# A change to a kernel

A Trainium2 kernel in raw Bass. Each change is traced through the code before it is run; then its result is given, and at the end why.

## The inputs

The reference program's inputs, by name, type and shape:

~~~text
x: float32 [64, 128, 128]
adj: float32 [64, 128, 128]
L0_gnn_W: float32 [128, 128]
L0_gnn_b: float32 [128]
L1_gnn_W1: float32 [128, 64]
L1_gnn_b1: float32 [128]
L1_gnn_W2: float32 [128, 128]
L1_gnn_b2: float32 [128]
L1_gnn_Wa: float32 [128, 128]
L1_gnn_Wd1: float32 [128, 128]
L1_gnn_bd1: float32 [128]
L1_gnn_Wd2: float32 [128, 128]
L1_gnn_bd2: float32 [128]
L2_gnn_W1: float32 [128, 128]
L2_gnn_b1: float32 [128]
L2_gnn_W2: float32 [128, 128]
L2_gnn_b2: float32 [128]
L2_gnn_W_ih: float32 [384, 128]
L2_gnn_W_hh: float32 [384, 128]
L2_gnn_b_ih: float32 [384]
L2_gnn_b_hh: float32 [384]
L3_gnn_W: float32 [256, 128]
L3_gnn_b: float32 [128]
~~~

## The kernel

This version passes the check below. Parts that the changes do not touch are left out, as marked.

~~~python
from contextlib import ExitStack
import numpy as np
import concourse.bass as bass
from concourse import mybir
F32 = mybir.dt.float32
BF16 = mybir.dt.bfloat16
I32 = mybir.dt.int32
ALU = mybir.AluOpType
ACT = mybir.ActivationFunctionType
AX = mybir.AxisListType
B, N, D = 64, 128, 128
NG = 64
# ... lines 13 to 21 stand in the diff
STEPS = G * UNROLL
NO_SLOT = 200.0
CUTOFF = 5.0
WIDTH = np.float32(CUTOFF) / np.float32(NG - 1)
COEFF = float(np.float32(-0.5) / (WIDTH * WIDTH))
LN2 = float(np.log(2.0))
SOFT_MAX = 20.0
EXP_MAX = float(np.exp(SOFT_MAX))
LN_EPS = 1e-5
# ... lines 31 to 36 stand in the diff
def active(h, n):
    return not isinstance(h, int) or 0 <= h < n
def group_steps(eng, body, depth, head=6):
# ... lines 40 to 46 left out
def chunk_steps(eng, step, depth):
    for k in range(UNROLL):
        step(0, k, k)
    with eng.Fori(1, G) as m:
        for k in range(UNROLL):
            step(m, k, m * UNROLL + k)
    for k in range(depth):
        step(G, k, STEPS + k)
def graph_steps(eng, body, depth):
    for t in range(4):
        body(t, t % 2)
    with eng.Fori(0, (B - 4) // 2) as i:
        for u in range(2):
# ... lines 60 to 65 stand in the diff
def carries():
    side = [None] * UNROLL
    for k in reversed(range(UNROLL)):
# ... lines 69 to 75 stand in the diff
    ctx = ExitStack()
    with ctx:
        def sb(name, shape, dt=F32):
            return ctx.enter_context(nc.sbuf_tensor(name, shape, dt))
        def sem(name):
            return ctx.enter_context(nc.semaphore(name))
        X = sb("X", [128, B * D])
        AT = sb("AT", [128, B * N])
        YR = sb("YR", [128, 2, B * N])
        Y, R = YR[:, 0, :], YR[:, 1, :]
        RANK = sb("RANK", [128, B * N], BF16)
        IOTA = sb("IOTA", [128, (NS + 4) * N], BF16)
        WT = sb("WT", [128, NW, 128])
        W0 = sb("W0", [128, 128])
        W3 = sb("W3", [128, 2, 128])
        ident = sb("ident", [128, 128])
# ... lines 92 to 97 stand in the diff
        STATB = sb("STATB", [128, 2, GB * 8 + 16])
# ... lines 99 to 105 stand in the diff
        b1c, b2c, bd1c, m1c = (COLB[:, k:k + 1] for k in range(4))
        brz = COLB[:, 4:6]
        bin_, bhn = COLB[:, 6:7], COLB[:, 9:10]
        offc = COLB[:, 10:11]
        bih, bhh = COLB[:, 4:7], COLB[:, 7:10]
        DEG, LNS, LNB = STAT[:, 0, :], STAT[:, 1, :], STAT[:, 2, :]
        def bank(k, n=1):
            return PS[:, k * 512:(k + n) * 512]
        class Carve:
            def __init__(self):
                self.at = 0
# ... lines 117 to 123 stand in the diff
        def by4(ap):
            return ap.rearrange("p (b n) -> p b n", b=GB)
# ... lines 126 to 130 left out
        s_gp = sem("gpsimd_constants")
# ... lines 132 to 140 left out
        s_rank = sem("rank_counted")
        s_rks = sem("rank_stored")
# ... lines 143 to 171 left out
        s_io = sem("iota_moved")
# ... lines 173 to 176 left out
        s_l3 = {n: sem(f"l3_{n}") for n in ("ac0", "ac1", "act", "ac", "oh", "c1", "r1", "c2", "c3",
                                            "z", "acc", "fold", "x")}
        s_l3r = sem("l3_relu")
        s_l3p = sem("l3_remainders")
        s_gl = {n: sem(f"l3g_{n}") for n in ("ac", "act", "acs", "sh", "oh", "c1", "r1", "c2", "c3", "z",
# ... lines 182 to 187 stand in the diff
            eng.sem_inc(s_passed, 1)
        c = Carve()
# ... lines 190 to 193 left out
        ADJ = [c(GC), c(GC)]
        MASK = [c(GC // 2, BF16), c(GC // 2, BF16)]
# ... lines 196 to 198 left out
        HB = [c(GC), c(GC)]
        TB = [c(GC), c(GC)]
        XB = [c(GC), c(GC)]
        UB = [c(GC), c(GC)]
        VB = [c(GC), c(GC)]
        RZ = [c(2 * GC), c(2 * GC)]
# ... lines 205 to 212 left out
        GS = [c(CC), c(CC)]
        HS = c(10 * N).rearrange("p (s i) -> p s i", i=N)
# ... lines 215 to 240 stand in the diff
                    one_round(r)
                    if last_dma:
# ... lines 243 to 248 stand in the diff
            def load_adj(t, u):
                if not active(t, G):
# ... lines 251 to 262 left out
            def save_ac(base):
                def step(m, k, t):
                    h = t - 1
                    if not active(h, STEPS):
                        return
                    sp.wait_ge(s_zc, due(h + 1, base))
                    sp.dma_start(acD[bass.ds(h + base, 1)].rearrange("c h w -> (c h) w"),
                                 ZC[0:NG + 1:NG, :]).then_inc(s_acd, 16)
                return step
            chunk_steps(sp, save_ac(0), 1)
# ... lines 273 to 279 stand in the diff
            sp.wait_ge(s_phase, 30)
            sp.drain().then_inc(s_phase, 1)
# ... lines 282 to 307 left out
        def _(pool):
            nc.gpsimd.memset(ident[:, :], 0.0).then_inc(s_gp, 1)
            nc.gpsimd.memset(identb[:, :], 0.0).then_inc(s_gp, 1)
            nc.gpsimd.memset(upto[:, :], 0.0).then_inc(s_gp, 1)
            nc.gpsimd.memset(ones[:, :], 1.0).then_inc(s_gp, 1)
            nc.gpsimd.memset(MLN2[:, :], -LN2).then_inc(s_gp, 1)
            nc.gpsimd.memset(PINF[:, :], -0.5).then_inc(s_gp, 1)
# ... lines 315 to 321 stand in the diff
                                    base=0, pattern=[[-1, 128]], channel_multiplier=1).then_inc(s_gp, 1)
            nc.gpsimd.affine_select(out=upto[:, :], in_=upto[:, :], compare_op=ALU.is_gt, fill=1.0,
                                    base=0, pattern=[[1, 128]], channel_multiplier=-1).then_inc(s_gp, 1)
            for at, n in ((0, NS), (NS, 4)):
# ... lines 326 to 336 stand in the diff
            pool.wait_ge(s_phase, 5)
            def ln_root(layer, add_bias=None):
# ... lines 339 to 359 left out
            def weigh(base, rbase):
                def step(m, k, t):
                    if not active(t, STEPS):
                        return
                    u = k % 2
                    b, slot, split = place(m, k)
                    if slot == 0 or split:
                        b2, q = (b + 1, 2 * k // BPG + 1) if split else (b, 2 * k // BPG)
                        pool.wait_ge(s_gp2, due((b2 - 1) * BPG, base * 2))
                        pool.sem_inc(s_passed, 1)
                        nc.gpsimd.tensor_copy(RF[q % 2], R[:, gsl(b2, 128)]).then_inc(s_rf, 1)
                    pool.wait_ge(s_oh, due(t + 1, base))
                    pool.wait_ge(s_z, due(t - 1, base))
                    pool.sem_inc(s_passed, 1)
                    nc.gpsimd.tensor_tensor(slots_of(PA[u], split), slots_of(OH[u], split),
                                            spread(AT, b, split), ALU.mult).then_inc(s_pa, 1)
                    pool.wait_ge(s_pa, due(t + 1, base))
                    pool.wait_ge(s_gp2, due(2 * (t - 1), base * 2))
                    nc.gpsimd.tensor_tensor(PA2[u], PA[u], PA[u], ALU.mult).then_inc(s_pa2, 1)
                return step
# ... lines 380 to 386 stand in the diff
                if active(t, G):
                    pool.wait_ge(s_p5[6], due(t - 1))
                    nc.gpsimd.tensor_tensor(by4(XB[u]), by4(X[:, gsl(t)]),
                                            ROWB[:, 1:2, :].to_broadcast([128, GB, 128]), ALU.add)\
# ... lines 391 to 397 left out
            def blend(t, u):
                h = t - 1
                if active(h, G):
# ... lines 401 to 406 left out
                    nc.gpsimd.tensor_tensor(UB[v], UB[v], RZ[v][:, GC:2 * GC], ALU.mult).then_inc(s_p8[7], 1)
                    pool.wait_ge(s_p8[7], due(h + 1))
                    nc.gpsimd.tensor_tensor(UB[v], UB[v], NB_[v], ALU.add).then_inc(s_p8[8], 1)
# ... lines 410 to 415 stand in the diff
            many = pool.value_load(FLAG[0:1, 0:1], min_val=0, max_val=1)
            with pool.If(many > 0):
                pool.nop()
            with pool.Else():
                def remainders(t, u):
                    if active(t, B):
# ... lines 422 to 427 left out
                        nc.gpsimd.tensor_tensor(PARTS[u][:, 2], REM[u], PARTS[u][:, 1], ALU.subtract)\
                          .then_inc(s_l3["c3"], 1)
                graph_steps(pool, remainders, 0)
            pool.drain().then_inc(s_phase, 1)
# ... lines 432 to 438 stand in the diff
                    nc.vector.reduce_sum(DEG[:, bass.ds(t * GB, GB)], by4(ADJ[u]), AX.X).then_inc(s_deg, 1)
                    dve.wait_ge(s_at, due(t + 1))
                    dve.wait_ge(s_rank, due(t - 1))
                    nc.vector.tensor_scalar(MASK[u], AT[:, gsl(t)], 0.0, None, ALU.not_equal).then_inc(s_mask, 1)
# ... lines 443 to 445 left out
                if active(h, G):
                    dve.wait_ge(s_rank, due(h + 1))
                    dve.wait_ge(s_mask, due(h * 2 + 2))
                    nc.vector.tensor_tensor(RANK[:, gsl(h)], RANK[:, gsl(h)], bank(2 + (1 - u)), ALU.add)\
# ... lines 450 to 455 stand in the diff
            nc.vector.tensor_tensor(COLB[:, 4:6], COLB[:, 4:6], COLB[:, 7:9], ALU.add).then_inc(s_prep, 1)
            nc.vector.reduce_sum(SUMW2, NATW[:, W2, :], AX.X).then_inc(s_prep, 1)
            nc.vector.tensor_tensor(W3[:, 0, :], W3N[:, 0, :], W3N[:, 1, :], ALU.subtract).then_inc(s_prep, 1)
            nc.vector.tensor_copy(W3[:, 1, :], W3N[:, 1, :]).then_inc(s_prep, 1)
            dve.wait_ge(s_prep, 5)
# ... lines 461 to 470 stand in the diff
            def ln_stats(layer, t, u):
# ... lines 472 to 522 left out
            def edges1(base, rbase, general):
                def step(m, k, t):
# ... lines 525 to 561 left out
                    if active(h, STEPS):
                        pre = bank(2 if u == 0 else 6, 2)
# ... lines 564 to 572 left out
            many = dve.value_load(FLAG[0:1, 0:1], min_val=0, max_val=1)
            with dve.If(many > 0):
                with dve.Fori(1, NR) as r:
                    nc.vector.tensor_scalar(IOTA[:, :], IOTA[:, :], float(NS), None, ALU.add).then_inc(s_io, 1)
# ... lines 577 to 582 stand in the diff
                if active(t, G):
                    dve.wait_ge(s_p5[0], due(t + 1))
                    dve.wait_ge(s_p5[5], due(t - 1))
                    nc.vector.tensor_scalar(TB[u], bank(u), bd1c, SOFT_MAX, ALU.add, ALU.min).then_inc(s_p5[1], 1)
# ... lines 587 to 646 left out
            with dve.If(many > 0):
# ... lines 648 to 652 left out
                with dve.Fori(0, B) as b:
# ... lines 654 to 667 left out
                    with dve.Fori(0, NR) as r:
# ... lines 669 to 673 left out
                        nc.vector.tensor_scalar(SHR[:, :], RANK[:, gsl(b, N)], SHV[:, 0:1], None, ALU.add)\
                          .then_inc(s_gl["sh"], 1)
# ... lines 676 to 682 stand in the diff
                        dve.wait_ge(s_gl["acc"], due(n * BPG + 1))
                        nc.vector.tensor_scalar(AC[0], bank(6)[:, 0:NS], 0.0, None, ALU.max)\
# ... lines 685 to 687 left out
                        for kb in range(BPG):
                            dve.wait_ge(s_gl["z"], due(n * BPG + kb + 2))
                            dve.wait_ge(s_gl["acc"], due(n * BPG + kb + 1))
                            for q in range(4):
                                s = kb * 4 + q
                                last = nc.vector.scalar_tensor_tensor(
# ... lines 694 to 703 left out
                    nc.vector.tensor_tensor(X[:, gsl(b, D)], X[:, gsl(b, D)], ACC[0][:, 0, :], ALU.add)\
                      .then_inc(s_gl["x"], 1)
# ... lines 706 to 738 stand in the diff
                        nc.vector.tensor_tensor(a[:, 0, :], a[:, 0, :], a[:, 1, :], ALU.max)\
                          .then_inc(s_l3["fold"], 1)
                        dve.wait_ge(s_l3["fold"], due(h * 2 + 2))
                        nc.vector.tensor_tensor(X[:, gsl(h, D)], X[:, gsl(h, D)], a[:, 0, :], ALU.add)\
# ... lines 743 to 747 left out
        def _(act):
# ... lines 749 to 820 left out
            def edges1(base):
                def step(m, k, t):
                    h = t - 1
                    if active(h, STEPS):
                        u = (k - 1) % 2
                        act.wait_ge(s_z, due(h + 1, base))
                        act.wait_ge(s_acd, due(h * 16, base * 16))
                        nc.scalar.copy(ZC, bank(0)).then_inc(s_zc, 1)
                        act.wait_ge(s_pre, due(h - 1, base))
                        nc.scalar.activation(GA[u], bank(0), ACT.Square, bias=offc).then_inc(s_sq, 1)
                        act.wait_ge(s_sq, due(h + 1, base))
                        nc.scalar.activation(GA[u], GA[u], ACT.Exp, scale=COEFF).then_inc(s_g, 1)
                    e = t - 2
                    if active(e, STEPS):
                        v = k % 2
                        act.wait_ge(s_hm, due(e - 1, base))
                        act.wait_ge(s_gp2, due(2 * e + 1, base * 2))
                        nc.scalar.copy(GS[v][:, 0:HC], bank(1)).then_inc(s_gc, 1)
                        act.wait_ge(s_pre, due(e + 1, base))
                        act.wait_ge(s_wf, due(e - 1, base))
                        nc.scalar.activation(SP[v], bank(2 if v == 0 else 6, 2), ACT.Exp, bias=b1c).then_inc(s_ex, 1)
                        act.wait_ge(s_min, due(e + 1, base))
                        nc.scalar.activation(SP[v], SP[v], ACT.Ln, bias=1.0).then_inc(s_ln, 1)
                        act.wait_ge(s_gp2, due(2 * e + 2, base * 2))
                        nc.scalar.copy(GS[v][:, HC:CC], bank(1)).then_inc(s_gc, 1)
                return step
# ... lines 847 to 853 stand in the diff
                if active(t, G):
                    act.wait_ge(s_p5[1], due(t + 1))
                    nc.scalar.activation(TB[u], TB[u], ACT.Exp).then_inc(s_p5[2], 1)
# ... lines 857 to 910 left out
            many = act.value_load(FLAG[0:1, 0:1], min_val=0, max_val=1)
            with act.If(many > 0):
                act.nop()
# ... lines 914 to 932 stand in the diff
                            nc.scalar.copy(PARTS[u][:, 1], REM[u]).then_inc(s_l3["c2"], 1)
                graph_steps(act, edges3, 1)
            act.drain().then_inc(s_phase, 1)
            act.wait_ge(s_phase, 50)
# ... lines 937 to 943 stand in the diff
                    pe.wait_ge(s_at, due(t - 1))
                    for q in range(GB):
                        last = nc.tensor.transpose(bank(u)[:, q * N:(q + 1) * N], ADJ[u][:, q * N:(q + 1) * N],
                                                   ident[:, :])
                    last.then_inc(s_tp, 1)
                h = t - 1
# ... lines 950 to 958 stand in the diff
                    last = nc.tensor.transpose(bank(4 + k // GB)[:, (q - k) * 128:(q - k + 1) * 128],
                                               NATW[:, q, :], ident[:, :])
                last.then_inc(s_wt, 1)
# ... lines 962 to 969 left out
            def layer0(t, u):
                h = t - 2
                if active(h, G):
                    pe.wait_ge(s_h, due(h + 1))
                    pe.wait_ge(s_p2[1], due(h - 1))
                    for q in range(GB):
                        last = mm(bank(u)[:, q * N:(q + 1) * N], HB[u][:, q * D:(q + 1) * D],
# ... lines 977 to 1012 left out
            def edges1(base, rbase):
                def step(m, k, t):
# ... lines 1015 to 1022 left out
                    if active(e, STEPS):
# ... lines 1024 to 1038 left out
                        for q in range(2):
                            last = mm(bank((2 if v == 0 else 6) + q), WT[q * NG:(q + 1) * NG, W1, :],
# ... lines 1041 to 1052 left out
                    if active(f, STEPS):
                        filters(1).then_inc(s_wf, 1)
                return step
# ... lines 1056 to 1062 stand in the diff
                if active(t, G):
                    pe.wait_ge(s_p5[4], due(t - 1))
                    mm(bank(u), WT[:, WD1, :], Y[:, gsl(t)], start=True, stop=True).then_inc(s_p5[0], 1)
                h = t - 2
                if active(h, G):
                    pe.wait_ge(s_p5[4], due(h + 1))
                    pe.wait_ge(s_p5[6], due(h - 1))
                    for q in range(GB):
                        last = mm(bank(2 + u)[:, q * D:(q + 1) * D], TB[u][:, q * N:(q + 1) * N], WT[:, WD2, :],
# ... lines 1072 to 1174 left out
            with pe.Else():
                def edges3(t, u):
                    if active(t, B):
# ... lines 1178 to 1180 left out
                        nc.tensor.transpose(bank(6 + u)[:, 0:NS], ACT_[u][0:NS, :], ident[0:NS, 0:NS])\
                            .then_inc(s_l3["act"], 1)
                    h = t - 1
                    if active(h, B):
# ... lines 1185 to 1195 stand in the diff
            pe.wait_ge(s_phase, 50)
_INS = ['x', 'adj', 'L0_gnn_W', 'L0_gnn_b', 'L1_gnn_W1', 'L1_gnn_b1', 'L1_gnn_W2', 'L1_gnn_b2', 'L1_gnn_Wa',
        'L1_gnn_Wd1', 'L1_gnn_bd1', 'L1_gnn_Wd2', 'L1_gnn_bd2', 'L2_gnn_W1', 'L2_gnn_b1', 'L2_gnn_W2',
        'L2_gnn_b2', 'L2_gnn_W_ih', 'L2_gnn_W_hh', 'L2_gnn_b_ih', 'L2_gnn_b_hh', 'L3_gnn_W', 'L3_gnn_b']
def kernel(**inputs):
# ... lines 1201 to 1203 left out
    arrays, io = {}, {}
    for name in _INS:
        a = np.ascontiguousarray(inputs[name])
        arrays[name + "_dram"] = a
        io[name] = nc.dram_tensor(name + "_dram", a.shape, mybir.dt.from_np(a.dtype), kind="ExternalInput").ap()
    io["out"] = nc.dram_tensor("out_dram", (B, N, D), F32, kind="ExternalOutput").ap()
# ... lines 1210 to 1212 left out
~~~

## The check

Each version is built for the chip and then run in the instruction-level simulator with its race detector on. The run must end, and the outputs must be finite and agree with the reference within bounds. A version can fail by a data race, a semaphore race, a deadlock, NaN or inf, wrong values, a read of memory that it has not written, or a refusal by the build. The simulator fills memory that was never written with NaN and refuses most reads of bytes that still belong to an earlier tile.

## Change 1, to the kernel above

~~~diff
--- before.py
+++ after.py
@@ -13,9 +13,12 @@
 GB = 4
 G = B // GB
 GC = GB * D
-NS = 16
+NS = 12
+NS3 = 20
+LATE = NS3 - NS
 NR = -(-N // NS)
 BPG = NS // 4
+BPG3 = NS3 // 4
 CC = 2 * GC
 HC = GC
 UNROLL = GB * BPG // 2
@@ -31,6 +34,7 @@
 DEG_EPS = 1e-8
 WA, W1, W2, WD1, WD2, M1, M2, IH, HH = 0, 1, 2, 3, 4, 5, 6, 7, 10
 NW = 13
+WORK_SIZE = 12900
 LOADS = 26
 def due(value, base=0):
     return 0 if isinstance(value, int) and value <= 0 else value + base
@@ -60,6 +64,14 @@
             body(i * 2 + (4 + u), u)
     for t in range(B, B + depth):
         body(t, t % 2)
+def late_steps(eng, body):
+    for t in range(8):
+        body(t, t % 2, t % 4)
+    with eng.Fori(0, (G - 8) // 4) as i:
+        for k in range(4):
+            body(i * 4 + (8 + k), k % 2, k)
+    for t in range(G, G + 6):
+        body(t, t % 2, t % 4)
 def place(m, k):
     j = 2 * k
     return m * GB + j // BPG, 4 * (j % BPG), j % BPG == BPG - 1
@@ -69,7 +81,8 @@
         _, slot, split = place(0, k)
         if slot or split:
             after_ = side[k + 1] if k + 1 < UNROLL else None
-            side[k] = 0 if split else 9 if after_ == 0 else 0
+            after_split = k > 0 and place(0, k - 1)[2]
+            side[k] = 0 if split else 9 if after_ == 0 or after_split else 0
     return side
 CARRY = carries()
 def build(nc, io):
@@ -92,6 +105,16 @@
         identb = sb("identb", [128, 128], BF16)
         upto = sb("upto", [128, 128], BF16)
         ones = sb("ones", [128, NG])
+        onesb = sb("onesb", [128, 128], BF16)
+        OV = sb("OV", [128, B])
+        OVB = sb("OVB", [128, B], BF16)
+        OFFE = sb("OFFE", [128, B])
+        OFFI = sb("OFFI", [128, B])
+        ACL = sb("ACL", [128, B * LATE])
+        IOTAC = sb("IOTAC", [128, N])
+        NEGC = sb("NEGC", [1, GC], BF16)
+        CS = sb("CS", [128, LATE])
+        B2R = sb("B2R", [128, N])
         ROWB = sb("ROWB", [128, 4, 128])
         COLB = sb("COLB", [128, 16])
         STAT = sb("STAT", [128, 3, B])
@@ -99,7 +122,7 @@
         ONE = sb("ONE", [1, 128])
         MX = sb("MX", [128, 24])
         FLAG = sb("FLAG", [1, 8], I32)
-        WORK = sb("WORK", [128, 14000])
+        WORK = sb("WORK", [128, WORK_SIZE])
         PS = ctx.enter_context(nc.psum_tensor("PS", [128, 8 * 512], F32))
         acD = nc.dram_tensor("ac_slots", (NR * STEPS, 2, HC), F32, kind="Internal").ap()
         ac_rows = acD.rearrange("c h w -> (c h w)").rearrange("(g s i) -> g s i", s=NS, i=N)
@@ -117,7 +140,7 @@
             def __call__(self, words, dt=F32):
                 a = WORK[:, self.at:self.at + words]
                 self.at += words
-                assert self.at <= 14000, self.at
+                assert self.at <= WORK_SIZE, self.at
                 return a if dt == F32 else a.bitcast(dt)
         def gsl(t, k=GC):
             return bass.ds(t * k, k)
@@ -182,6 +205,11 @@
                                              "acc", "fold", "x")}
         s_out = sem("out_stored")
         s_flag = sem("flag_made")
+        s_off = sem("late_offsets")
+        s_ladj = [sem("late_adj0"), sem("late_adj1")]
+        s_late = {n: sem(f"late_{n}") for n in (
+            "edge", "ri", "rib", "ofb", "ag", "ags", "ma", "rk", "pa", "pa2", "z", "sm", "sq", "g", "rit", "ritc",
+            "d1", "d", "pre", "gath", "acv", "acl", "ex", "mn", "ln", "sp", "wf", "m1", "m2", "y", "ya", "b2")}
         def leave_round(eng, r):
             eng.drain().then_inc(s_gen, 1)
             eng.wait_ge(s_gen, due(r * 5))
@@ -215,26 +243,43 @@
         YT = c(N)
         RF = [c(128), c(128)]
         c = Carve()
-        OH3 = [c(NS * N // 2, BF16).rearrange("p (s i) -> p s i", i=N) for _ in range(2)]
+        LADJ = [c(GC), c(GC)]
+        RI = [c(GC) for _ in range(4)]
+        RIT = [c(GC) for _ in range(4)]
+        UPTO = c(GC)
+        OFB = [c(GC // 2, BF16) for _ in range(2)]
+        RIB = [c(GC // 2, BF16) for _ in range(2)]
+        AGS = [c(GC), c(GC)]
+        MA = [c(GC // 2, BF16) for _ in range(2)]
+        LPA = [c(GC), c(GC)]
+        LPA2 = [c(GC), c(GC)]
+        LGA = c(GC)
+        LSP = [c(GC), c(GC)]
+        LM = c(GC)
+        LD1 = c(GB * LATE)
+        LD = [c(GB * LATE), c(GB * LATE)]
+        c = Carve()
+        OH3 = [c(NS3 * N // 2, BF16).rearrange("p (s i) -> p s i", i=N) for _ in range(2)]
         PARTS = [c(3 * D, BF16).rearrange("p (k w n) -> p k w n", k=3, w=2) for _ in range(2)]
         REM = [c(2 * D).rearrange("p (w n) -> p w n", w=2) for _ in range(2)]
         ACT_ = [c(N), c(N)]
         AC = [c(NS), c(NS)]
         ACC = [c(GC).rearrange("p (s o) -> p s o", o=D) for _ in range(2)]
-        MSG = [[c(GC).rearrange("p (s o) -> p s o", o=D) for _ in range(BPG - 1)] for _ in range(2)]
+        MSG = [[c(GC).rearrange("p (s o) -> p s o", o=D) for _ in range(BPG3 - 1)] for _ in range(2)]
         SHR = c(N // 2, BF16)
         SHV = c(1)
+        IOTA3 = c(NS3 * N // 2, BF16).rearrange("p (s i) -> p s i", i=N)
         def spread(ap, b, split):
             if split:
                 return ap[:, bass.ds(b * N, 2 * N)].rearrange("p (g a i) -> p g a i", g=2, a=1)\
                     .to_broadcast([128, 2, 4, N])
             return ap[:, gsl(b, N)].rearrange("p (a i) -> p a i", a=1).to_broadcast([128, 8, N])
         def spread_rank(b):
-            return RANK[:, gsl(b, N)].rearrange("p (a i) -> p a i", a=1).to_broadcast([128, NS, N])
+            return RANK[:, gsl(b, N)].rearrange("p (a i) -> p a i", a=1).to_broadcast([128, NS3, N])
         def slots_of(ap, split):
             return ap.rearrange("p (g s i) -> p g s i", g=2, i=N) if split else \
                 ap.rearrange("p (s i) -> p s i", i=N)
-        def general_rounds(eng, one_round, last_dma=False):
+        def general_rounds(eng, one_round, late, last_dma=False):
             many = eng.value_load(FLAG[0:1, 0:1], min_val=0, max_val=1)
             with eng.If(many > 0):
                 with eng.Fori(1, NR) as r:
@@ -243,6 +288,12 @@
                         eng.wait_ge(s_acd, due((r + 1) * (16 * STEPS)))
                         eng.sem_inc(s_passed, 1)
                     leave_round(eng, r)
+            with eng.Else():
+                late_steps(eng, late)
+        def slot_adj(v, b, s):
+            return AC[v][:, s:s + 1] if s < NS else ACL[:, bass.ds(b * LATE + (s - NS), 1)]
+        def g4(ap, q):
+            return ap[:, q * N:(q + 1) * N]
         block = ctx.enter_context(nc.Block())
         @block.sync
         def _(sp):
@@ -273,7 +324,12 @@
             sp.wait_ge(s_acd, 16 * STEPS)
             sp.drain().then_inc(s_phase, 1)
             sp.wait_ge(s_phase, 20)
-            general_rounds(sp, lambda r: chunk_steps(sp, save_ac(r * STEPS), 1), last_dma=True)
+            def late(t, u, r4):
+                if active(t, G):
+                    sp.wait_ge(s_late["ag"], due(t - 1))
+                    sp.dma_start(by4(LADJ[u]), io["adj"][bass.ds(t * GB, GB), :, :]
+                                 .rearrange("b i j -> i b j")).then_inc(s_ladj[u], 16)
+            general_rounds(sp, lambda r: chunk_steps(sp, save_ac(r * STEPS), 1), late, last_dma=True)
             sp.drain().then_inc(s_phase, 1)
             sp.wait_ge(s_phase, 25)
             sp.drain().then_inc(s_phase, 1)
@@ -315,7 +371,8 @@
             nc.gpsimd.memset(MX[:, :], 0.0).then_inc(s_gp, 1)
             nc.gpsimd.memset(COLB[:, 11:16], -0.5).then_inc(s_gp, 1)
             nc.gpsimd.memset(ONE[:, :], 1.0).then_inc(s_gp, 1)
-            pool.wait_ge(s_gp, 9)
+            nc.gpsimd.memset(onesb[:, :], 1.0).then_inc(s_gp, 1)
+            pool.wait_ge(s_gp, 10)
             nc.gpsimd.affine_select(out=ident[:, :], in_=ident[:, :], compare_op=ALU.not_equal, fill=1.0,
                                     base=0, pattern=[[-1, 128]], channel_multiplier=1).then_inc(s_gp, 1)
             nc.gpsimd.affine_select(out=identb[:, :], in_=identb[:, :], compare_op=ALU.not_equal, fill=1.0,
@@ -326,11 +383,18 @@
                 nc.gpsimd.iota(IOTA[:, at * N:(at + n) * N].rearrange("p (s i) -> p s i", i=N),
                                pattern=[[1, n], [0, N]], base=1, channel_multiplier=0,
                                allow_small_or_imprecise_dtypes=True).then_inc(s_gp, 1)
+            nc.gpsimd.iota(IOTAC[:, :], pattern=[[1, N]], base=1, channel_multiplier=0,
+                           allow_small_or_imprecise_dtypes=True).then_inc(s_gp, 1)
+            nc.gpsimd.iota(NEGC[0:1, :].rearrange("p (g c) -> p g c", g=GB), pattern=[[0, GB], [-1, N]],
+                           base=-(NS + 1), channel_multiplier=0, allow_small_or_imprecise_dtypes=True)\
+              .then_inc(s_gp, 1)
+            nc.gpsimd.iota(CS[:, :], pattern=[[-1, LATE]], base=0, channel_multiplier=1,
+                           allow_small_or_imprecise_dtypes=True).then_inc(s_gp, 1)
             for h in range(2):
-                pool.wait_ge(s_gp, 14 + h)
+                pool.wait_ge(s_gp, 18 + h)
                 nc.gpsimd.iota(offc[h * NG:(h + 1) * NG, :], pattern=[[0, 1]], base=0, channel_multiplier=1,
                                allow_small_or_imprecise_dtypes=True).then_inc(s_gp, 1)
-            pool.wait_ge(s_gp, 16)
+            pool.wait_ge(s_gp, 20)
             pool.wait_ge(s_d0, 1)
             nc.gpsimd.tensor_tensor(DEG, DEG, PINF, ALU.pow).then_inc(s_d0, 1)
             pool.drain().then_inc(s_phase, 1)
@@ -380,7 +444,17 @@
             chunk_steps(pool, weigh(0, 0), 0)
             pool.drain().then_inc(s_phase, 1)
             pool.wait_ge(s_phase, 20)
-            general_rounds(pool, lambda r: chunk_steps(pool, weigh(r * STEPS, r * B), 0))
+            def late(t, u, r4):
+                h = t - 3
+                if active(h, G):
+                    v = 1 - u
+                    pool.wait_ge(s_late["pa"], due(h + 1))
+                    pool.wait_ge(s_late["gath"], due(h - 1))
+                    nc.gpsimd.tensor_tensor(LPA2[v], LPA[v], LPA[v], ALU.mult).then_inc(s_late["pa2"], 1)
+                if active(t, G):
+                    pool.wait_ge(s_late["edge"], due(2 * (t + 1)))
+                    nc.gpsimd.tensor_tensor(RI[r4], RI[r4], UPTO, ALU.mult).then_inc(s_late["ri"], 1)
+            general_rounds(pool, lambda r: chunk_steps(pool, weigh(r * STEPS, r * B), 0), late)
             pool.drain().then_inc(s_phase, 1)
             pool.wait_ge(s_phase, 25)
             def xb1(t, u):
@@ -410,6 +484,9 @@
             group_steps(pool, blend, 1)
             pool.drain().then_inc(s_phase, 1)
             pool.wait_ge(s_phase, 40)
+            for at in range(0, NS3, 4):
+                nc.gpsimd.iota(IOTA3[:, at:at + 4, :], pattern=[[1, 4], [0, N]], base=at + 1,
+                               channel_multiplier=0, allow_small_or_imprecise_dtypes=True).then_inc(s_io, 1)
             group_steps(pool, ln_root(3), 0)
             pool.drain().then_inc(s_phase, 1)
             pool.wait_ge(s_phase, 45)
@@ -432,7 +509,7 @@
             pool.wait_ge(s_phase, 50)
         @block.vector
         def _(dve):
-            dve.wait_ge(s_gp, 16)
+            dve.wait_ge(s_gp, 20)
             def ranks(t, u):
                 if active(t, G):
                     dve.wait_ge(s_adj[u], (t - u) * 8 + 16)
@@ -450,6 +527,8 @@
                       .then_inc(s_rks, 1)
                     nc.vector.reduce_max(MX[0:1, bass.ds(h, 1)], PS[0:1, (3 - u) * 512:(4 - u) * 512], AX.X)\
                       .then_inc(s_rks, 1)
+                    nc.vector.tensor_scalar(OV[:, bass.ds(h * GB, GB)], bank(4 + (1 - u))[:, 0:GB], -float(NS), 0.0,
+                                            ALU.add, ALU.max).then_inc(s_rks, 1)
             group_steps(dve, ranks, 1)
             nc.vector.tensor_scalar(offc, offc, -float(WIDTH), None, ALU.mult).then_inc(s_prep, 1)
             dve.wait_ge(s_w, 16 * LOADS)
@@ -461,10 +540,20 @@
             nc.vector.scalar_tensor_tensor(b2c, SUMW2, -LN2, b2c, ALU.mult, ALU.add).then_inc(s_prep, 1)
             dve.wait_ge(s_deg, G)
             nc.vector.tensor_scalar(DEG, DEG, DEG_EPS, None, ALU.add).then_inc(s_d0, 1)
-            dve.wait_ge(s_rks, 2 * G)
-            nc.vector.reduce_max(MX[0:1, G:G + 1], MX[0:1, 0:G], AX.X).then_inc(s_flag, 1)
+            dve.wait_ge(s_rks, 3 * G)
+            nc.vector.tensor_copy(OVB[:, :], OV[:, :]).then_inc(s_off, 1)
+            dve.wait_ge(s_off, 2)
+            nc.vector.tensor_copy(OFFI[:, :], bank(7)[:, 0:B]).then_inc(s_off, 1)
+            nc.vector.tensor_tensor(OFFE[:, :], bank(7)[:, 0:B], OV[:, :], ALU.subtract).then_inc(s_off, 1)
+            dve.wait_ge(s_off, 4)
+            nc.vector.reduce_max(MX[0:1, G + 1:G + 2], OFFI[0:1, :], AX.X).then_inc(s_flag, 1)
             dve.wait_ge(s_flag, 1)
-            nc.vector.tensor_scalar(FLAG[0:1, 0:1], MX[0:1, G:G + 1], float(NS) + 0.5, None, ALU.is_gt)\
+            nc.vector.tensor_scalar(MX[0:1, G:G + 1], MX[0:1, G + 1:G + 2], float(NS3 - N), None, ALU.add)\
+              .then_inc(s_flag, 1)
+            dve.wait_ge(s_flag, 2)
+            nc.vector.reduce_max(MX[0:1, G + 2:G + 3], MX[0:1, 0:G + 1], AX.X).then_inc(s_flag, 1)
+            dve.wait_ge(s_flag, 3)
+            nc.vector.tensor_scalar(FLAG[0:1, 0:1], MX[0:1, G + 2:G + 3], float(NS3) + 0.5, None, ALU.is_gt)\
               .then_inc(s_flag, 1)
             dve.drain().then_inc(s_phase, 1)
             dve.wait_ge(s_phase, 5)
@@ -577,6 +666,70 @@
                     dve.wait_ge(s_io, r)
                     chunk_steps(dve, edges1(r * STEPS, (r * 2) * G, True), 4)
                     leave_round(dve, r)
+            with dve.Else():
+                nc.vector.tensor_scalar(LM[:, 0:N], ident[:, :], b2c, None, ALU.mult).then_inc(s_late["b2"], 1)
+                def late(t, u, r4):
+                    v = 1 - u
+                    h = t - 6
+                    if active(h, G):
+                        dve.wait_ge(s_late["y"], due(h + 1))
+                        nc.vector.tensor_tensor(Y[:, gsl(h)], Y[:, gsl(h)], bank(1), ALU.add)\
+                          .then_inc(s_late["ya"], 1)
+                    h = t - 5
+                    if active(h, G):
+                        dve.wait_ge(s_late["wf"], due(h + 1))
+                        dve.wait_ge(s_late["b2"], 3)
+                        dve.wait_ge(s_late["y"], due(h))
+                        nc.vector.tensor_tensor(by4(LM), by4(bank(7)), B2R[:, :].rearrange("p (a n) -> p a n", a=1)
+                                                .to_broadcast([128, GB, N]), ALU.add).then_inc(s_late["m1"], 1)
+                        dve.wait_ge(s_late["m1"], due(h + 1))
+                        dve.wait_ge(s_late["gath"], due(h + 1))
+                        nc.vector.tensor_tensor(LM, LM, bank(6), ALU.mult).then_inc(s_late["m2"], 1)
+                    h = t - 4
+                    if active(h, G):
+                        dve.wait_ge(s_late["ex"], due(h + 1))
+                        nc.vector.tensor_scalar(LSP[u], LSP[u], EXP_MAX, None, ALU.min).then_inc(s_late["mn"], 1)
+                    h = t - 2
+                    if active(h, G):
+                        dve.wait_ge(s_late["rk"], due(h + 1))
+                        dve.wait_ge(s_late["ags"], due(h + 1))
+                        dve.wait_ge(s_late["z"], due(h - 1))
+                        dve.wait_ge(s_late["sm"], due(h - 1))
+                        dve.wait_ge(s_late["pa2"], due(h - 1))
+                        nc.vector.scalar_tensor_tensor(LPA[u], bank(2), 0.0, AGS[u], ALU.is_equal, ALU.mult)\
+                          .then_inc(s_late["pa"], 1)
+                    h = t - 3
+                    if active(h, G):
+                        offs, adj_c = (bank(5)[:, k:k + GB].rearrange("p (g a) -> p g a", a=1)
+                                       .to_broadcast([128, GB, LATE]) for k in (GB, 0))
+                        d1, d = (a.rearrange("p (g s) -> p g s", g=GB) for a in (LD1, LD[v]))
+                        dve.wait_ge(s_late["sm"], due(h + 1))
+                        dve.wait_ge(s_late["d"], due(h))
+                        nc.vector.tensor_tensor(d1, CS[:, :].rearrange("p (a s) -> p a s", a=1)
+                                                .to_broadcast([128, GB, LATE]), offs, ALU.is_equal)\
+                          .then_inc(s_late["d1"], 1)
+                        dve.wait_ge(s_late["d1"], due(h + 1))
+                        dve.wait_ge(s_late["acv"], due(h - 1))
+                        nc.vector.tensor_tensor(d, d1, adj_c, ALU.mult).then_inc(s_late["d"], 1)
+                    h = t - 1
+                    if active(h, G):
+                        dve.wait_ge(s_late["ag"], due(h + 1))
+                        dve.wait_ge(s_late["rk"], due(h - 1))
+                        nc.vector.tensor_scalar(MA[v], bank(0), 0.0, None, ALU.not_equal).then_inc(s_late["ma"], 1)
+                    h = t - 4
+                    if active(h, G):
+                        dve.wait_ge(s_late["ln"], due(h + 1))
+                        nc.vector.scalar_tensor_tensor(LSP[u], bank(4), b1c, LSP[u], ALU.add, ALU.max)\
+                          .then_inc(s_late["sp"], 1)
+                    if active(t, G):
+                        c_ = IOTAC[:, :].rearrange("p (a n) -> p a n", a=1).to_broadcast([128, GB, N])
+                        lo, hi = (o[:, bass.ds(t * GB, GB)].rearrange("p (g a) -> p g a", a=1)
+                                  .to_broadcast([128, GB, N]) for o in (OFFE, OFFI))
+                        dve.wait_ge(s_late["rit"], due(t - 3))
+                        nc.vector.tensor_tensor(by4(RI[r4]), c_, lo, ALU.is_gt).then_inc(s_late["edge"], 1)
+                        dve.wait_ge(s_late["ri"], due(t))
+                        nc.vector.tensor_tensor(by4(UPTO), c_, hi, ALU.is_le).then_inc(s_late["edge"], 1)
+                late_steps(dve, late)
             dve.drain().then_inc(s_phase, 1)
             dve.wait_ge(s_phase, 25)
             def nodes1(t, u):
@@ -676,7 +829,7 @@
                         dve.wait_ge(s_gl["sh"], due(b * (2 * NR + 1) + r * 2 + 5))
                         dve.wait_ge(s_gl["z"], due(n * BPG + 1))
                         nc.vector.tensor_tensor(
-                            OH3[0], SHR[:, :].rearrange("p (a i) -> p a i", a=1).to_broadcast([128, NS, N]),
+                            OH3[0][:, 0:NS, :], SHR[:, :].rearrange("p (a i) -> p a i", a=1).to_broadcast([128, NS, N]),
                             IOTA[:, 0:NS * N].rearrange("p (s i) -> p s i", i=N), ALU.is_equal)\
                           .then_inc(s_gl["oh"], 1)
                         dve.wait_ge(s_gl["act"], due(n + 2))
@@ -706,33 +859,32 @@
             with dve.Else():
                 def edges3(t, u):
                     if active(t, B):
-                        dve.wait_ge(s_l3["z"], due((t - 1) * BPG))
-                        nc.vector.tensor_tensor(OH3[u], spread_rank(t), IOTA[:, 0:NS * N]
-                                                .rearrange("p (s i) -> p s i", i=N), ALU.is_equal)\
+                        dve.wait_ge(s_l3["z"], due((t - 1) * BPG3))
+                        nc.vector.tensor_tensor(OH3[u], spread_rank(t), IOTA3, ALU.is_equal)\
                           .then_inc(s_l3["oh"], 1)
                         dve.wait_ge(s_l3["act"], due(t + 1))
-                        dve.wait_ge(s_l3r, due((t - 1) * (BPG - 1)))
+                        dve.wait_ge(s_l3r, due((t - 1) * (BPG3 - 1)))
                         nc.vector.tensor_scalar(AC[u], bank(6 + u)[:, 0:NS], 0.0, None, ALU.max)\
                           .then_inc(s_l3["ac"], 1)
                     h = t - 1
                     if active(h, B):
                         v = 1 - u
                         a, msg = ACC[v], MSG[v]
-                        for kb in range(1, BPG - 1):
-                            dve.wait_ge(s_l3r, due(h * (BPG - 1) + kb + 1))
+                        for kb in range(1, BPG3 - 1):
+                            dve.wait_ge(s_l3r, due(h * (BPG3 - 1) + kb + 1))
                             if kb > 1:
-                                dve.wait_ge(s_l3["acc"], due(h * (BPG - 1) + kb - 1))
+                                dve.wait_ge(s_l3["acc"], due(h * (BPG3 - 1) + kb - 1))
                             nc.vector.tensor_tensor(a, msg[0] if kb == 1 else a, msg[kb], ALU.max)\
                               .then_inc(s_l3["acc"], 1)
-                        dve.wait_ge(s_l3["z"], due(h * BPG + BPG))
-                        dve.wait_ge(s_l3["acc"], due(h * (BPG - 1) + BPG - 2))
+                        dve.wait_ge(s_l3["z"], due(h * BPG3 + BPG3))
+                        dve.wait_ge(s_l3["acc"], due(h * (BPG3 - 1) + BPG3 - 2))
                         for q in range(4):
-                            s = (BPG - 1) * 4 + q
+                            s = (BPG3 - 1) * 4 + q
                             last = nc.vector.scalar_tensor_tensor(
-                                a[:, q, :], bank(BPG - 1)[:, q * D:(q + 1) * D], AC[v][:, s:s + 1], a[:, q, :],
+                                a[:, q, :], bank(BPG3 - 1)[:, q * D:(q + 1) * D], slot_adj(v, h, s), a[:, q, :],
                                 ALU.mult, ALU.max)
                         last.then_inc(s_l3["acc"], 1)
-                        dve.wait_ge(s_l3["acc"], due((h + 1) * (BPG - 1)))
+                        dve.wait_ge(s_l3["acc"], due((h + 1) * (BPG3 - 1)))
                         nc.vector.tensor_tensor(a[:, 0:2, :], a[:, 0:2, :], a[:, 2:4, :], ALU.max)\
                           .then_inc(s_l3["fold"], 1)
                         dve.wait_ge(s_l3["fold"], due(h * 2 + 1))
@@ -847,7 +999,49 @@
             chunk_steps(act, edges1(0), 3)
             act.drain().then_inc(s_phase, 1)
             act.wait_ge(s_phase, 20)
-            general_rounds(act, lambda r: chunk_steps(act, edges1(r * STEPS), 3))
+            def late(t, u, r4):
+                v = 1 - u
+                if isinstance(t, int) and t == 0:
+                    act.wait_ge(s_late["b2"], 2)
+                    nc.scalar.copy(B2R[:, :], bank(7)[:, 0:N]).then_inc(s_late["b2"], 1)
+                h = t - 4
+                if active(h, G):
+                    act.wait_ge(s_late["pre"], due(h + 1))
+                    act.wait_ge(s_late["wf"], due(h - 1))
+                    nc.scalar.activation(LSP[u], bank(4), ACT.Exp, bias=b1c).then_inc(s_late["ex"], 1)
+                h = t - 1
+                if active(h, G):
+                    act.wait_ge(s_late["ag"], due(h + 1))
+                    act.wait_ge(s_late["pa"], due(h - 1))
+                    nc.scalar.copy(AGS[v], bank(0)).then_inc(s_late["ags"], 1)
+                h = t - 4
+                if active(h, G):
+                    act.wait_ge(s_late["mn"], due(h + 1))
+                    nc.scalar.activation(LSP[u], LSP[u], ACT.Ln, bias=1.0).then_inc(s_late["ln"], 1)
+                h = t - 3
+                if active(h, G):
+                    act.wait_ge(s_late["z"], due(h + 1))
+                    act.wait_ge(s_late["pre"], due(h))
+                    nc.scalar.activation(LGA[0:NG, :], bank(3)[0:NG, :], ACT.Square, bias=offc[0:NG, :])\
+                      .then_inc(s_late["sq"], 1)
+                    act.wait_ge(s_late["sq"], due(h + 1))
+                    nc.scalar.activation(LGA[0:NG, :], LGA[0:NG, :], ACT.Exp, scale=COEFF)\
+                      .then_inc(s_late["g"], 1)
+                    act.wait_ge(s_late["rit"], due(h + 1))
+                    act.wait_ge(s_late["y"], due(h - 3))
+                    nc.scalar.copy(RIT[(r4 - 3) % 4], bank(1)).then_inc(s_late["ritc"], 1)
+                if active(t, G):
+                    act.wait_ge(s_late["rk"], due(t - 1))
+                    nc.scalar.copy(by4(OFB[u]), OFFE[:, bass.ds(t * GB, GB)].rearrange("p (g a) -> p g a", a=1)
+                                   .to_broadcast([128, GB, N])).then_inc(s_late["ofb"], 1)
+                    act.wait_ge(s_late["ri"], due(t + 1))
+                    nc.scalar.copy(RIB[u], RI[r4]).then_inc(s_late["rib"], 1)
+                h = t - 4
+                if active(h, G):
+                    act.wait_ge(s_late["acv"], due(h + 1))
+                    nc.scalar.activation(ACL[:, gsl(h, GB * LATE)], bank(5)[:, 16:16 + GB * LATE], ACT.Relu)\
+                      .then_inc(s_late["acl"], 1)
+            general_rounds(act, lambda r: chunk_steps(act, edges1(r * STEPS), 3), late)
             act.drain().then_inc(s_phase, 1)
             act.wait_ge(s_phase, 25)
             def nodes1(t, u):
@@ -914,19 +1108,19 @@
             with act.Else():
                 def edges3(t, u):
                     if active(t, B):
-                        act.wait_ge(s_l3["z"], due((t - 1) * BPG))
+                        act.wait_ge(s_l3["z"], due((t - 1) * BPG3))
                         nc.scalar.copy(PARTS[u][:, 0], YR[:, :, gsl(t, 128)]).then_inc(s_l3["c1"], 1)
                     h = t - 1
-                    for kb in range(BPG - 1):
+                    for kb in range(BPG3 - 1):
                         if active(h, B):
                             v = 1 - u
                             act.wait_ge(s_l3["ac"], due(h + 1))
-                            act.wait_ge(s_l3["z"], due(h * BPG + kb + 1))
-                            act.wait_ge(s_l3["acc"], due((h - 1) * (BPG - 1)))
+                            act.wait_ge(s_l3["z"], due(h * BPG3 + kb + 1))
+                            act.wait_ge(s_l3["acc"], due((h - 1) * (BPG3 - 1)))
                             for q in range(4):
                                 s = kb * 4 + q
                                 last = nc.scalar.activation(MSG[v][kb][:, q, :], bank(kb)[:, q * D:(q + 1) * D],
-                                                            ACT.Relu, scale=AC[v][:, s:s + 1])
+                                                            ACT.Relu, scale=slot_adj(v, h, s))
                             last.then_inc(s_l3r, 1)
                         if kb == 1 and active(t, B):
                             act.wait_ge(s_l3["r1"], due(t + 1))
@@ -937,7 +1131,7 @@
         @block.tensor
         def _(pe):
             mm = nc.tensor.matmul
-            pe.wait_ge(s_gp, 16)
+            pe.wait_ge(s_gp, 20)
             def ranks(t, u):
                 if active(t, G):
                     pe.wait_ge(s_adj[u], (t - u) * 8 + 16)
@@ -950,9 +1144,16 @@
                 if active(h, G):
                     v = 1 - u
                     pe.wait_ge(s_mask, due(h * 2 + 1))
-                    pe.wait_ge(s_rks, due((h - 1) * 2))
-                    mm(bank(2 + v), upto[:, :], MASK[v], start=True, stop=True).then_inc(s_rank, 1)
+                    pe.wait_ge(s_rks, due((h - 1) * 3))
+                    mm(bank(2 + v), upto[:, :], MASK[v], start=True, stop=True)
+                    for q in range(GB):
+                        last = mm(bank(4 + v)[:, q:q + 1], g4(MASK[v], q), onesb[:, 0:1], start=(q == 0), stop=True,
+                                  skip_group_check=True)
+                    last.then_inc(s_rank, 1)
             group_steps(pe, ranks, 1)
+            pe.wait_ge(s_off, 1)
+            mm(bank(7)[:, 0:B], upto[:, :], OVB[:, :], start=True, stop=True).then_inc(s_off, 1)
+            pe.wait_ge(s_off, 4)
             pe.wait_ge(s_w, 16 * LOADS)
             for k in range(0, NW, GB):
                 for q in range(k, min(k + GB, NW)):
@@ -1056,7 +1257,93 @@
             chunk_steps(pe, edges1(0, 0), 3)
             pe.drain().then_inc(s_phase, 1)
             pe.wait_ge(s_phase, 20)
-            general_rounds(pe, lambda r: chunk_steps(pe, edges1(r * STEPS, r * B), 3))
+            def late(t, u, r4):
+                v = 1 - u
+                if isinstance(t, int) and t == 0:
+                    pe.wait_ge(s_late["b2"], 1)
+                    mm(PS[0:NG, 7 * 512:7 * 512 + N], ones[:, :], LM[:, 0:N], start=True, stop=True)
+                    mm(PS[NG:128, 7 * 512:7 * 512 + N], ones[:, :], LM[:, 0:N], start=True, stop=True)\
+                        .then_inc(s_late["b2"], 1)
+                h = t - 4
+                if active(h, G):
+                    pe.wait_ge(s_late["g"], due(h + 1))
+                    pe.wait_ge(s_late["sp"], due(h))
+                    mm(bank(4), WT[0:NG, W1, :], LGA[0:NG, :], start=True, stop=True).then_inc(s_late["pre"], 1)
+                    pe.wait_ge(s_late["pa2"], due(h + 1))
+                    pe.wait_ge(s_late["m2"], due(h))
+                    for q in range(GB):
+                        last = mm(g4(bank(6), q), g4(LPA2[u], q), R[:, bass.ds(h * GC + q * D, D)], start=(q == 0),
+                                  stop=True, skip_group_check=True)
+                    last.then_inc(s_late["gath"], 1)
+                h = t - 5
+                if active(h, G):
+                    pe.wait_ge(s_late["sp"], due(h + 1))
+                    pe.wait_ge(s_late["b2"], 3)
+                    pe.wait_ge(s_late["m1"], due(h))
+                    for q in range(GB):
+                        last = mm(g4(bank(7), q), g4(LSP[v], q), WT[:, W2, :], start=(q == 0), stop=True,
+                                  skip_group_check=True)
+                    last.then_inc(s_late["wf"], 1)
+                h = t - 6
+                if active(h, G):
+                    pe.wait_ge(s_late["m2"], due(h + 1))
+                    pe.wait_ge(s_late["ritc"], due(min(h + 3, G) if isinstance(t, int) else h + 3))
+                    for q in range(GB):
+                        last = mm(g4(bank(1), q), g4(LM, q), g4(RIT[(r4 - 6) % 4], q), start=(q == 0), stop=True,
+                                  skip_group_check=True)
+                    last.then_inc(s_late["y"], 1)
+                h = t - 3
+                if active(h, G):
+                    pe.wait_ge(s_late["pa"], due(h + 1))
+                    pe.wait_ge(s_late["sq"], due(h))
+                    mm(PS[0:NG, 3 * 512:4 * 512], ones[:, :], LPA[v], start=True, stop=True).then_inc(s_late["z"], 1)
+                    pe.wait_ge(s_late["d"], due(h))
+                    for q in range(GB):
+                        mm(bank(5)[:, q:q + 1], g4(LPA[v], q), ones[:, 0:1], start=(q == 0), stop=True,
+                           skip_group_check=True)
+                    for q in range(GB):
+                        last = mm(bank(5)[:, GB + q:GB + q + 1], g4(RI[(r4 - 3) % 4], q),
+                                  OFFE[:, bass.ds(h * GB + q, 1)], start=False, stop=True, skip_group_check=True)
+                    last.then_inc(s_late["sm"], 1)
+                h = t - 2
+                if active(h, G):
+                    pe.wait_ge(s_late["ma"], due(h + 1))
+                    pe.wait_ge(s_late["ofb"], due(h + 1))
+                    pe.wait_ge(s_late["rib"], due(h + 1))
+                    pe.wait_ge(s_late["pa"], due(h))
+                    mm(bank(2), upto[:, :], MA[u], start=True, stop=True, skip_group_check=True)
+                    mm(bank(2), onesb[0:1, :], NEGC[0:1, :], start=False, stop=True, skip_group_check=True)
+                    for q in range(GB):
+                        last = mm(g4(bank(2), q), g4(OFB[u], q), g4(RIB[u], q), start=False, stop=True,
+                                  skip_group_check=True)
+                    last.then_inc(s_late["rk"], 1)
+                h = t - 1
+                if active(h, G):
+                    pe.wait_ge(s_ladj[v], (h - v) * 8 + 16)
+                    pe.wait_ge(s_late["ri"], due(h + 1))
+                    pe.wait_ge(s_late["ags"], due(h))
+                    pe.wait_ge(s_late["ma"], due(h))
+                    for q in range(GB):
+                        last = mm(g4(bank(0), q), g4(LADJ[v], q), g4(RI[(r4 - 1) % 4], q), start=(q == 0), stop=True,
+                                  skip_group_check=True)
+                    last.then_inc(s_late["ag"], 1)
+                h = t - 3
+                if active(h, G):
+                    pe.wait_ge(s_late["ya"], due(h - 2))
+                    pe.wait_ge(s_late["ritc"], due(h))
+                    for q in range(GB):
+                        last = nc.tensor.transpose(g4(bank(1), q), g4(RI[(r4 - 3) % 4], q), ident[:, :])
+                    last.then_inc(s_late["rit"], 1)
+                h = t - 4
+                if active(h, G):
+                    pe.wait_ge(s_late["d"], due(h + 1))
+                    pe.wait_ge(s_late["ritc"], due(h + 1))
+                    pe.wait_ge(s_late["acl"], due(h))
+                    for q in range(GB):
+                        last = mm(bank(5)[:, 16 + q * LATE:16 + (q + 1) * LATE], g4(RIT[r4], q),
+                                  LD[u][:, q * LATE:(q + 1) * LATE], start=(q == 0), stop=True, skip_group_check=True)
+                    last.then_inc(s_late["acv"], 1)
+            general_rounds(pe, lambda r: chunk_steps(pe, edges1(r * STEPS, r * B), 3), late)
             pe.drain().then_inc(s_phase, 1)
             pe.wait_ge(s_phase, 25)
             def nodes1(t, u):
@@ -1185,11 +1472,11 @@
                         v = 1 - u
                         pe.wait_ge(s_l3["oh"], due(h + 1))
                         pe.wait_ge(s_l3["c3"], due(h + 1))
-                        for kb in range(BPG):
-                            if kb < BPG - 1:
-                                pe.wait_ge(s_l3r, due((h - 1) * (BPG - 1) + kb + 1))
+                        for kb in range(BPG3):
+                            if kb < BPG3 - 1:
+                                pe.wait_ge(s_l3r, due((h - 1) * (BPG3 - 1) + kb + 1))
                             else:
-                                pe.wait_ge(s_l3["acc"], due(h * (BPG - 1)))
+                                pe.wait_ge(s_l3["acc"], due(h * (BPG3 - 1)))
                             slots(PARTS[v], OH3[v], bank(kb), kb).then_inc(s_l3["z"], 1)
                 graph_steps(pe, edges3, 1)
             pe.drain().then_inc(s_phase, 1)
~~~

### Trace

1. The hunks, in order.
 - Constants: NS 16→12, new NS3=20, LATE=8, BPG3=5, WORK_SIZE=12900. Derived values become BPG=3, UNROLL=6, STEPS=96, NR=11.
 - `late_steps` and `carries` (loop shape, carry index).
 - SBUF additions: onesb, OV, OVB, OFFE, OFFI, ACL, IOTAC, NEGC, CS, B2R. The WORK tensor and its assert change.
 - Semaphores `s_off`, `s_ladj`, `s_late`. A carve for the late stage, a layer 3 carve with IOTA3, and `general_rounds` with an Else.
 - SP: LADJ loads. Pool: extra constants, LPA2, RI, IOTA3.
 - DVE: OV in `ranks`, offsets and FLAG, its late body, layer 3 with NS3.
 - ACT: late body, layer 3 counts.
 - PE: counts in banks 4 and 5, offsets in bank 7, late body in banks 0 to 7, layer 3 counts.

2. Space. The late carve is 1024+2048+2048+512+512+512+1024+512+1024+1024+512+1024+512+32+64 = 12384 words, under 12900. Layer 3 is 2560+768+512+256+24+1024+4096+64+1+1280 = 10585. The first carve has left-out lines. The named SBUF additions total 5280 bytes; WORK gives back 4400 and IOTA 1024, so the total falls by 144 bytes. Nothing is refused on space by the printed lines.

3. Constants on Pool: 10 memsets, 3 selects, 2 iotas to 15, three new iotas to 18, two offc to 20. The waits `18 + h` and 20 agree. NEGC runs from -13 to -140, exact in bf16.

4. `carries` at NS=12: place gives k=0 slot 0, k=1 split, k=2 slot 4, k=3 slot 0, k=4 split, k=5 slot 4. The side list is None, 0, 9, None, 0, 9. HS has ten slots, so index 9 exists. The consumers are left out.

5. `ranks`: three increments of `s_rks` per group. PE waits `due((h - 1) * 3)` before rewriting banks 2+v and 4+v, which covers the reads of group h-2. The N=1 matmuls start only at q=0. The Trainium skill's PSUM page says a later matmul onto cleared bits overwrites, so disjoint columns are right. Is bank 7 free for the offset matmul? Its readers reach `s_off` 4, and PE waits `s_off` 4 before the weight transposes reach banks 4 to 7. That closes it.

6. FLAG: MX[0:16] holds maximum degrees, MX[16] the largest late total minus 108, MX[18] their maximum. The test `NS3 + 0.5` gives 1 only when a degree exceeds 20 or a graph has more than 128 late edges. MX has 24 columns. With FLAG 0 every engine enters `late_steps`.

7. Late inputs. RI comes from DVE and is masked by Pool; `wait_ge(s_late["edge"], due(2 * (t + 1)))` covers both writes. RI[r4] is rewritten after `rit` reaches t-3, the last PE use of group t-4. LADJ[u] is reloaded after `ag` t-1, and PE waits 16, 16, 32, 32 for groups 0 to 3. These hold.

8. Bank 0 is read by ACT (`AGS`) and DVE (`MA`) after the same `ag` wait. Question: does anything order those two reads? Nothing printed does. They share bytes as reads only, so no data is lost by a byte-level view, though the Trainium skill's PSUM page warns that simultaneous reads of one bank by two engines collide. This stays a possible fault that depends on timing.

9. Bank 5 at t=4. PE issues `sm` for group 1, then `acv` for group 0 into columns 16 to 47. DVE reads columns 0 to 7 for group 1 after `sm` reaches 2. Does `acv` wait for that read? It waits `d` at 1, which is group 0. The columns are disjoint, so this too is a collision that needs overlap in time.

10. The waits as a cycle. PE at iteration t runs, in queue order, h=t-4 (`pre`, `gath`), h=t-5 (`wf`), h=t-6 (`y`). Before `gath` stands `pe.wait_ge(s_late["m2"], due(h))`. DVE runs ya for t-6, then m1 and m2 for t-5.

11. By hand, t=4. PE has h=0: `g` 1 came from ACT iteration 3, `pa2` 1 from Pool iteration 3, `m2` 0 passes. `gath` becomes 1. The h=t-5 and t-6 blocks are inactive. DVE at t=4 has h=-1 for m1/m2, so `m2` remains 0. ACT and DVE complete `ex`, `mn`, `ln`, `sp` for group 0, so `sp` becomes 1.

12. t=5. PE has h=1: `g` 2 comes from ACT iteration 4, `sp` 1 is there, `pre` becomes 2, `pa2` 2 comes from Pool iteration 4. Then PE waits `m2` >= 1. The first `m2` increment is DVE's at t=5 for h=0, behind `dve.wait_ge(s_late["wf"], due(h + 1))`, that is `wf` >= 1. `wf` for group 0 is the `filters` block of PE's own iteration 5, `h = t - 5`, and it stands after the `gath` block in PE's program.

13. Could another line raise `wf` or `m2` sooner? `wf` is incremented only in that block; at t=4 its h is -1 and `active` is false. `m2` is incremented only after `m1`, which follows the `wf` wait. Does the tensor queue pass the wait? The reorder that the Trainium skill's TensorE page gives is LDWEIGHTS pulled ahead, with matmuls in program order; `pe.wait_ge` precedes the `wf` matmuls on that one stream. So PE waits on DVE and DVE waits on PE. A later trip has a second loop of the same kind: `gath` at t=6 needs `m2` 2, which DVE issues after ya for group 0, which needs `y` from PE's iteration 6.

14. Remaining engines. SP then stops at `ag`, ACT and Pool at their next counters, and no engine reaches phase 25. Layer 3 with BPG3=5 uses banks 0 to 4 and `s_l3["z"]` in fives, matching both sides. IOTA3 is written after phase 40 and read after phase 45; whether other work of that phase shares its WORK words cannot be told from the printed lines.

15. Weighing. The cycle of step 12 holds on every schedule once FLAG is 0, the case for graphs within 20 neighbours and 128 late edges. The collisions of steps 8 and 9 come earlier in program order but need overlap and touch reads or disjoint columns. A FLAG of 1 would skip the late code and could let the version pass. The forecast is a hang in iteration 5 of the late stage.

Verdict before the run: it deadlocks (chance of passing: 7 in 100).

### Result

The version failed with a data race.

~~~text
PsumBankConflict: PSUM bank conflict (core 0): DVE READ(PS) and the earlier Activation READ(PS) both use PSUM bank 0, partitions 0-31, and nothing orders them: the earlier instruction is Activation instruction #903 and engine DVE is only synchronized with Activation instructions through #899.
Prior Instruction I-6077 : ACT TensorCopy wait:S[late_pa]>=0 out=[dt.float32@WORK_set+6656:[[12900, 128], [1, 512]]] in=[dt.float32@PS_set:[[4096, 128], [1, 512]]]  update:S[late_ags]++1
Current Instruction I-3114 : DVE TensorScalarPtr wait:S[late_rk]>=0 out=[dt.bfloat16@WORK_set+15360:[[25800, 128], [1, 512]]] in=[dt.float32@PS_set:[[4096, 128], [1, 512]], 0] op0=AluOpType.not_equal reverse0=False op1=AluOpType.bypass reverse1=False apply_transpose=False is_tensor_scalar_addr=False is_scalar_tensor_tensor=False is_tensor_tensor_scan=False negate_second_output=False  update:S[late_ma]++1
~~~

## Trying a fix

Step 8 found it: I-6077 is ACT's `AGS` copy, #903; I-3114 is DVE's `MA` read of bank 0, synchronized only through #899. DVE must await `ags`. Step 9's bank 5 needs ordering both ways, and steps 12 and 13's cycles need `gath` after `wf` and `y`.

~~~diff
--- before.py
+++ after.py
@@ -715,4 +715,5 @@
                     if active(h, G):
                         dve.wait_ge(s_late["ag"], due(h + 1))
+                        dve.wait_ge(s_late["ags"], due(h + 1))
                         dve.wait_ge(s_late["rk"], due(h - 1))
                         nc.vector.tensor_scalar(MA[v], bank(0), 0.0, None, ALU.not_equal).then_inc(s_late["ma"], 1)
@@ -1270,10 +1271,4 @@
                     pe.wait_ge(s_late["sp"], due(h))
                     mm(bank(4), WT[0:NG, W1, :], LGA[0:NG, :], start=True, stop=True).then_inc(s_late["pre"], 1)
-                    pe.wait_ge(s_late["pa2"], due(h + 1))
-                    pe.wait_ge(s_late["m2"], due(h))
-                    for q in range(GB):
-                        last = mm(g4(bank(6), q), g4(LPA2[u], q), R[:, bass.ds(h * GC + q * D, D)], start=(q == 0),
-                                  stop=True, skip_group_check=True)
-                    last.then_inc(s_late["gath"], 1)
                 h = t - 5
                 if active(h, G):
@@ -1293,4 +1288,12 @@
                                   skip_group_check=True)
                     last.then_inc(s_late["y"], 1)
+                h = t - 4
+                if active(h, G):
+                    pe.wait_ge(s_late["pa2"], due(h + 1))
+                    pe.wait_ge(s_late["m2"], due(h))
+                    for q in range(GB):
+                        last = mm(g4(bank(6), q), g4(LPA2[u], q), R[:, bass.ds(h * GC + q * D, D)], start=(q == 0),
+                                  stop=True, skip_group_check=True)
+                    last.then_inc(s_late["gath"], 1)
                 h = t - 3
                 if active(h, G):
@@ -1299,4 +1302,5 @@
                     mm(PS[0:NG, 3 * 512:4 * 512], ones[:, :], LPA[v], start=True, stop=True).then_inc(s_late["z"], 1)
                     pe.wait_ge(s_late["d"], due(h))
+                    pe.wait_ge(s_late["acl"], due(h - 1))
                     for q in range(GB):
                         mm(bank(5)[:, q:q + 1], g4(LPA[v], q), ones[:, 0:1], start=(q == 0), stop=True,
@@ -1337,5 +1341,5 @@
                 h = t - 4
                 if active(h, G):
-                    pe.wait_ge(s_late["d"], due(h + 1))
+                    pe.wait_ge(s_late["d"], due(min(h + 2, G) if isinstance(t, int) else h + 2))
                     pe.wait_ge(s_late["ritc"], due(h + 1))
                     pe.wait_ge(s_late["acl"], due(h))
~~~

DVE reads bank 0 after ACT, and bank 5 alternates `sm`, `d`, `acv`, `acl`. With `gath` behind `wf` and `y`, DVE can issue `m2` for the group before it. Each new wait names work whose own needs come earlier in PE's order, and the cap at `G` keeps the tail reachable. No space is added. The remaining risk is layer 3: left-out counts, or `IOTA3` sharing words that phase 40 still uses. Chance of passing: 72 in 100.

The patched version passed the check.

The run confirms that the three mends together pass, though no hunk was tested alone and the patched version was not run on a chip. "DVE must await `ags`" is too strong: ACT could await `ma` instead. The patch cures the fault, giving up the overlap of the two bank 0 reads. DVE's `ag` wait before `MA` is now implied by `ags`. The forecast's layer 3 risk guessed at left-out lines.

## Why change 1 failed

The deciding rule is in the Trainium skill's PSUM page: two engines on one bank and quadrant collide, read against read included. In the printed lines of `edges1`, ACT alone makes both the `ZC` and `GA` reads of bank 0, in one queue; the late stage adds a reader on another engine. A chip would be harmed whenever the reads overlap: the page reports wrong read data and `PSUM_COLLISION`.

The trace in hindsight. Step 8 met the right pair and answered correctly that nothing orders the reads. It then set the finding aside as "reads only", "a possible fault that depends on timing", although it had cited the page that rules out such reads. Step 15 repeated this with "touch reads or disjoint columns" and ranked the hang first. Missing order suffices for the checker, and this pair sits at iteration 1, four iterations before the hang.

Step 9 likewise played down bank 5 for its disjoint columns; the page says a different address in the same bank and quadrant still collides. It also missed ACT's `acl` read of bank 5 against the next `sm` matmuls. The patched version adds an `acl` wait before `sm` and raises the `d` wait before `acv` to `h + 2`, capped at `G` in the tail.

The hang of steps 12 and 13 recounts correctly from the code, but no run showed it. Only a name in step 12 is wrong: `filters` raises `s_wf` in `edges1`, while the late `wf` block is a plain `mm` loop. The patched version removes both cycles by placing `gath` after the `wf` and `y` blocks.

To carry over. When a change lets two engines access one PSUM bank in the same quadrant, check that waits order each pair of their accesses, directly or through another engine; two reads count, and so do disjoint columns. Then rank faults by the iteration in which they are first met.
